# Windowed softmax plus linear attention, then top-2 mixture-of-experts feed-forward

A Trainium2 kernel in raw Bass, and a series of changes to it. Each change is traced through the code, then its result is given.

The kernel gives each engine its own instruction stream in one block, and counted semaphores are the ordering between the streams. Four groups of four 128-token chunks are normalised, projected and split into bf16 parts, with key and value projections copied from four PSUM banks into `kv_tok`. Sixteen chunks of four units each then compute window scores with their row maxima subtracted before the exponential, squared linear scores, and a running state carried from chunk to chunk. `post` runs the later stages of earlier chunks alongside: output projection, residual, second norm, gating, and a running count that gives each token its slot among the expert rows. Two extra rounds of `post` finish the last rows, and `run_steps` then applies the experts.

## The inputs

The reference program's inputs, by name, type and shape:

~~~text
L0_attn_x: float32 [2, 1024, 128]
L0_attn_norm_w: float32 [128]
L0_attn_Wq: float32 [128, 128]
L0_attn_Wk: float32 [128, 128]
L0_attn_Wv: float32 [128, 128]
L0_attn_Wqf: float32 [8, 16]
L0_attn_Wkf: float32 [8, 16]
L0_attn_Wout: float32 [256, 128]
L0_ffn_Wgate: float32 [128, 8]
L0_ffn_bgate: float32 [8]
L0_ffn_W1: float32 [8, 128, 256]
L0_ffn_b1: float32 [8, 256]
L0_ffn_W2: float32 [8, 128, 256]
L0_ffn_b2: float32 [8, 256]
L0_ffn_Wg: float32 [8, 256, 256]
L0_ffn_bg: float32 [8, 256]
L0_ffn_Wl: float32 [8, 256, 256]
L0_ffn_bl: float32 [8, 256]
L0_ffn_W3: float32 [8, 256, 128]
L0_ffn_b3: float32 [8, 128]
~~~

## The kernel

This version passes the check below. Parts that the changes do not touch are left out, as marked.

~~~python
from contextlib import ExitStack
import numpy as np
import concourse.bass as bass
from concourse import mybir
ALU = mybir.AluOpType
ACT = mybir.ActivationFunctionType
AX = mybir.AxisListType
F32 = mybir.dt.float32
BF16 = mybir.dt.bfloat16
B, T, D = 2, 1024, 128
H, HD = 16, 8
WINDOW = 64
CH = 128
NC = B * T // CH
GC = 4
NG = NC // GC
GT = GC * CH
UNITS = 4
UD = HD + 1
NF = UD * (UD + 1) // 2
FS = 48
SLOTW = 288
PR = 2 * FS
NP = H // 2
SLOTS = [(0, 2), (1, 1), (2, 0), (0, 1), (1, 0), (0, 0)]
RUNS = [(0, 0, 0, 3), (3, 0, 1, 2), (5, 0, 2, 1)]
KP = HD * len(SLOTS)
ROW_VALID, ROW_ONE = KP + WINDOW, KP + WINDOW + 1
KR = KP + WINDOW + 2
BIG = -1.0e30
E, F = 8, 256
TOPK = 2
N = B * T
REGION = N + CH
ROW = D + 2 * E
NT = TOPK * N // CH + E - 1
MORE = NT - E
RESULTS = TOPK * N
EPS_LN, EPS_RMS, EPS_LIN = 1e-5, 1e-6, 1e-6
def constants():
# ... lines 41 to 68 left out
    c["iota8"] = np.tile(np.arange(E, dtype=np.float32), (128, 1))
    c["region0"] = np.tile(np.arange(E, dtype=np.float32) * REGION, (128, 1))
# ... lines 71 to 74 left out
    pad[:, D + E:] = TOPK * N + np.arange(CH)[:, None]
    c["padrows"] = pad
    c["tiles"] = np.arange(MORE, dtype=np.float32)[None]
    bf = mybir.dt.np(BF16)
    c["before"] = np.triu(np.ones((128, 128), np.float32), 1).astype(bf)
    c["ones"] = np.ones((128, 128), np.float32).astype(bf)
    c["sums"] = sums.reshape(KR, 2 * PR).astype(bf)
    c["qrows"], c["arows"], c["krows"] = (x.reshape(KR - KP, H * CH).astype(bf) for x in (qrows, arows, krows))
    c["valid"] = valid.reshape(NC, H * CH).astype(bf)
    c["minus_ident"] = (-np.eye(128, dtype=np.float32)).astype(bf)
    return c
def build(nc, ins, con, out):
    with ExitStack() as ctx:
        sb = lambda n, s, d=F32: ctx.enter_context(nc.sbuf_tensor(n, s, d))
        sem = lambda n: ctx.enter_context(nc.semaphore(n))
        dram = lambda n, s, d=F32: nc.dram_tensor(n, s, d).ap()
        qa_parts = dram("qa_parts", (3, HD, 2, H, N), BF16)
        k_parts = dram("k_parts", (3, HD, H, WINDOW + N), BF16)
        routed = dram("routed", (E * REGION + CH, ROW))
        results = dram("results", (RESULTS, D))
        ident = sb("ident", [128, 128])
        minus_ident = sb("minus_ident", [128, 128], BF16)
        sums = sb("sums", [KR, 2, PR], BF16)
        blockdiag = sb("blockdiag", [D, D])
        state_t = sb("state_t", [128, 2 * PR])
        epslin = sb("epslin", [128, 2 * H])
        norm_w = sb("norm_w", [D, 1])
        wq = sb("wq", [D, D])
        wqT = sb("wqT", [D, D])
        wkv = sb("wkv", [D, 2, D])
        wout = sb("wout", [D, 2, D])
# ... lines 106 to 126 left out
        ks_ = sb("ks", [128, 2, 2, H, CH], BF16)
        qas, qs, as_, ks = qas_[0:KR], qas_[0:KR, :, 0], qas_[0:KR, :, 1], ks_[0:KR]
        u_tok = sb("u_tok", [CH, H, UD])
        usum = sb("usum", [CH, H])
        ut = sb("ut", [CH, H, UD])
        phik = sb("phik", [CH, 2, H, FS])
        v1 = sb("v1", [CH, 2, 2, 2, SLOTW])
        state = sb("state", [PR, 2, 2, CH])
        mrow = sb("mrow", [128, 2, 4])
        mlow = sb("mlow", [128, 2, 4], BF16)
        mhigh = mrow[:].rearrange("p b k -> p (b k)").bitcast(BF16).rearrange("p (b k z) -> p b k z", b=2, z=2)[:, :, :, 1]
        phiq = sb("phiq", [PR, 2, 4, CH])
        amat = sb("amat", [CH, 2, 4, CH])
        pmat = sb("pmat", [CH, 2, 8, WINDOW])
        linT = sb("linT", [128, 2, 2, CH])
        winT = sb("winT", [128, 2, 2, CH])
        zrec = sb("zrec", [CH, 2 * H])
        att = sb("att", [CH, 2 * H, HD])
        catT = sb("catT", [D, 3, CH])
# ... lines 146 to 201 left out
        ps = ctx.enter_context(nc.psum_tensor("ps", [128, 8, 512], F32))
        still = sb("still", [128, 512], BF16)
        SQ, ST, A, OUT0, OUT1, PHI, KV, TR = range(8)
        KV_BANKS = (OUT0, OUT1, PHI, KV)
        i_in, n_in, w_in, f_in, c_in, r_in, s_in = (sem(n) for n in ("i_in", "n_in", "w_in", "f_in", "c_in", "r_in", "s_in"))
        x_in = [sem(f"x_in{g}") for g in range(NG)]
        zeroed = sem("zeroed")
        still_ready = sem("still_ready")
        wstep, wstep_c = sem("wstep"), sem("wstep_c")
        mv_ready, ve_ready, pow_ready, rb_ready, h_ready = (sem(n) for n in ("mv_ready", "ve_ready", "pow_ready", "rb_ready", "h_ready"))
        hps_ready, hT_ready = sem("hps_ready"), sem("hT_ready")
        proj_ready, part0, rest1, part1, part2 = (sem(n) for n in ("proj_ready", "part0", "rest1", "part1", "part2"))
        kv_proj, kv_even, kv_odd = sem("kv_proj"), sem("kv_even"), sem("kv_odd")
        parts_out = [sem(f"parts_out{g}") for g in range(NG)]
        keys0_in, keys1_in, win_in, lin_in = ([sem(f"{n}{p}") for p in range(2)] for n in ("keys0_in", "keys1_in", "win_in", "lin_in"))
        sq_ready, max_done, mlow_ready = sem("sq_ready"), sem("max_done"), sem("mlow_ready")
        a_ready, square_done, amask_ready = sem("a_ready"), sem("square_done"), sem("amask_ready")
        phi_ready, phisq_done, inter_done = sem("phi_ready"), sem("phisq_done"), sem("inter_done")
        us, ut_done, v1_ready, phik_ready, cross_ready, kv_ready, state_t_ready, state_turned, state_done, state_zeroed = (sem(n) for n in ("us", "ut_done", "v1_ready", "phik_ready", "cross_ready", "kv_ready", "state_t_ready", "state_turned", "state_done", "state_zeroed"))
        st_ready, exp_done, out_ready, evac_done = sem("st_ready"), sem("exp_done"), sem("out_ready"), sem("evac_done")
        t_out, t_cat, cat_copied, wout_ready = (sem(n) for n in ("t_out", "t_cat", "cat_copied", "wout_ready"))
        den_ready, rec_ready, att_ready = (sem(n) for n in ("den_ready", "rec_ready", "att_ready"))
        xaffine, xh_ready, x1_ready, st2_done, mv2_ready, ve2_ready, rstd2_ready, h2_ready = (
            sem(n) for n in ("xaffine", "xh_ready", "x1_ready", "st2_done", "mv2_ready", "ve2_ready", "rstd2_ready", "h2_ready"))
        done = sem("done")
# ... lines 227 to 242 left out
        BETWEEN = (((12, 128), (12, 128), (6, 512), (7, 512)), ((0, 0), (6, 128), (6, 512), (0, 0)))
        TX, X2, X1, G, L, Y = SQ, ST, A, (OUT0, OUT1), (KV, TR), PHI
        def slot32(tile, h):
            lo = 128 * (h // 4 % 2) + 32 * (h % 4)
            return tile[:, h // 8, lo:lo + 32]
        def values16(tile, lo, hi):
            return tile.rearrange("p a (r x) -> p a r x", r=2)[:, :, :, 0:128].rearrange("p a r (g f) -> p a r g f", f=32)[:, :, :, :, lo:hi]
        def folded(c):
            return c % (T // CH) != T // CH - 1, c - c // (T // CH)
        def run_steps(engine, step, places=()):
            def expert_of(t):
                if t < E:
# ... lines 255 to 268 left out
        N_W, N_F, N_C, N_R, N_E = 3, 4, 3, 12, 18
        WRITES = 6
        QUARTER = 16 * len(RUNS)
        split = lambda n: ins[n].rearrange("(a e) f -> a e f", a=1).to_broadcast([128, E, ins[n].shape[1]])
        def part_of(g, t, part):
            if t == 1:
                return kp[:, part, bass.ds(g * GT + WINDOW, GT)]
            return qa[:, t // 2, part, bass.ds(g * GT, GT)]
        def half_of_results(k):
            return results[k * N:(k + 1) * N, :].rearrange("(p c) d -> p c d", p=CH)
        def positions_of(r):
            return ps[:, TR if r < NC - 3 else ST, 384:384 + 2 * E]
        def pad_regions(engine):
            engine.wait_ge(tail_ready, 1)
            for e in range(E):
                row = engine.value_load(tail_i[0:1, e:e + 1], min_val=0, max_val=E * REGION - CH)
                engine.dma_start(routed[bass.ds(row, CH), :], padrows[:]).then_inc(padded, 16)
        block = ctx.enter_context(nc.Block())
        @block.sync
        def _(sp):
            for g in range(NG):
                sp.dma_start(x_all[:, g * GC:(g + 1) * GC], x_dram[:, g * GC:(g + 1) * GC]).then_inc(x_in[g], 16)
            for dst, src in ((wfeat[:, 0, :], ins["WqfT"]), (wfeat[:, 1, :], ins["WkfT"]), (blockdiag[:], con["blockdiag"]), (wqT[:], ins["WqT"])):
                sp.dma_start(dst, src).then_inc(f_in, 16)
# ... lines 293 to 297 left out
            for dst, name in ((minus_ident, "minus_ident"), (sums, "sums"), (epslin, "epslin")):
                sp.dma_start(dst[:].rearrange("r a f -> r (a f)") if name == "sums" else dst[:], con[name]).then_inc(c_in, 16)
            def router_in():
                for dst, name in ((iota8, "iota8"), (region0, "region0"), (vals[:].rearrange("p c k w -> p (c k w)"), "vals"), (before, "before"), (ones, "ones"),
# ... lines 302 to 305 left out
                sp.dma_start(wgate[:], ins["Wgate"]).then_inc(r_in, 16)
                sp.dma_start(bgate[:], ins["bgate"].rearrange("(a e) -> a e", a=1).to_broadcast([128, E])).then_inc(r_in, 16)
            def write_parts(g):
                sp.wait_ge(part2, 3 * (g + 1))
                for p in range(3):
# ... lines 311 to 313 left out
                    sp.dma_start(k_parts[2 - p, :, :, lo:WINDOW + (g + 1) * GT].rearrange("d h t -> h d t"),
                                 kp[:, p, lo:WINDOW + (g + 1) * GT]).then_inc(parts_out[g], 16)
            def load_queries(c, p, a, landed):
                for s, qp, kpp, n in RUNS:
                    sp.dma_start(qas[HD * s:HD * (s + n), p, a],
                                 qa_parts[qp:qp + n, :, a, :, c * CH:(c + 1) * CH].rearrange("s d h t -> (s d) h t")).then_inc(landed, 16)
            def load_keys(c, p, w, landed):
                for s, qp, kpp, n in RUNS:
                    lo = c * CH + w * WINDOW
                    sp.dma_start(ks[HD * s:HD * (s + n), p, w],
                                 k_parts[kpp:kpp + n, :, :, lo:lo + CH].rearrange("s d h t -> (s d) h t")).then_inc(landed, 16)
# ... lines 325 to 401 left out
        def _(pe):
            mm = nc.tensor.matmul
            def keep_running(times, cols):
                for _ in range(times):
                    mm(ps[:, PHI, 0:cols], still[:, 0:128], still[:, 0:cols], start=True, stop=True)
            def weights_folded():
                pe.wait_ge(f_in, 16 * N_F)
                mm(ps[:, KV, 0:D], wfeat[:, 0, :], wfeat[:, 1, :], start=True, stop=True).then_inc(wstep, 1)
                pe.wait_ge(wstep_c, 1)
                mm(ps[:, PHI, 0:D], wqT[:], mblk[:], start=True, stop=True).then_inc(wstep, 1)
            def transposes(g):
                pe.wait_ge(h_ready, g + 1)
                if not isinstance(g, int) or g:
                    pe.wait_ge(hT_ready, g)
                for cc in range(GC):
                    t = nc.tensor.transpose(ps[:, TR, cc * CH:(cc + 1) * CH], h_tok[:, cc, :], ident[:])
                t.then_inc(hps_ready, 1)
            def group(g, last):
                pe.wait_ge(hT_ready, g + 1)
                if not g:
                    pe.wait_ge(w_in, 16 * N_W)
                for t, w in enumerate((wq[:], wkv[:, 0, :], wa[:])):
                    if not isinstance(g, int) or g:
                        pe.wait_ge(rest1, 3 * (g - 1) + t + 1)
                    if not g and t == 2:
                        weights_folded()
                        pe.wait_ge(wstep_c, 2)
                    mm(ps[:, SQ + t, :], w, hT[:, bass.ds(g * GT + WINDOW, GT)], start=True, stop=True).then_inc(proj_ready, 1)
                if not last:
                    transposes(g + 1)
                for cc in range(GC):
                    bank, lo = KV_BANKS[cc], g * GT + cc * CH
                    if g:
                        pe.wait_ge((kv_even, kv_odd)[cc % 2], (GC * (g - 1) + cc) // 2 + 1)
                    mm(ps[:, bank, 0:2 * D], hT[:, lo + WINDOW:lo + WINDOW + CH], wkv[:].rearrange("p a d -> p (a d)"),
                       start=True, stop=True)
                    mm(ps[:, bank, 2 * D:3 * D], hT[:, lo:lo + CH], wkv[:, 1, :],
                       start=True, stop=True).then_inc(kv_proj, 1)
            pe.wait_ge(still_ready, 1)
            keep_running(18, 512)
# ... lines 442 to 444 left out
            for g in range(NG):
                group(g, g == NG - 1)
            pe.wait_ge(kv_even, NC // 2)
            pe.wait_ge(kv_odd, NC // 2)
            pe.wait_ge(rest1, 3 * NG)
            pe.wait_ge(c_in, 16 * N_C)
            def positions(r):
                pe.wait_ge(r_member, r + 1)
                at = positions_of(r)
                mm(at[:, 0:E], before[:], member[:], start=True, stop=True)
                mm(at[:, E:2 * E], ones[:], member[:], start=True, stop=True).then_inc(pos_ready, 1)
            def post(c, u, p):
                has = [0 <= c - k < NC for k in range(4)]
                if c == 1 and u == 0:
                    pe.wait_ge(r_in, 16 * N_R)
                if u == 0 and has[1]:
                    pe.wait_ge(evac_done, 2 * c)
                    if c < NC and folded(c - 1)[0]:
                        pe.wait_ge(state_done, folded(c - 1)[1] + 1)
                    if c > 1:
                        pe.wait_ge(x1_ready, c - 1)
                    if c > 2:
                        pe.wait_ge(r_logit, c - 2)
                    for k in range(2):
                        nc.tensor.transpose(ps[:, TR, k * CH:(k + 1) * CH], linT[:, 1 - p, k, :], ident[:])
                    for k in range(2):
                        t = nc.tensor.transpose(ps[:, TR, (2 + k) * CH:(3 + k) * CH], winT[:, 1 - p, k, :], ident[:])
                    t.then_inc(t_out, 1)
                if u == 1 and (has[1] or has[2]):
                    if has[1]:
                        pe.wait_ge(att_ready, c)
                    else:
                        pe.wait_ge(x1_ready, NC)
                        pe.wait_ge(r_logit, c - 2)
                    if has[3] and c - 3 < NC - 2:
                        positions(c - 3)
                    if has[1]:
                        for k in range(2):
                            t = nc.tensor.transpose(ps[:, TR, k * CH:(k + 1) * CH], att[:, k * H:(k + 1) * H].rearrange("p h d -> p (h d)"), ident[:])
                    if has[2]:
                        pe.wait_ge(h2_ready, c - 1)
                        t = nc.tensor.transpose(ps[:, TR, 2 * CH:3 * CH], h2[:, p, :], ident[:])
                    t.then_inc(t_cat, 1)
                if u == 2 and (has[1] or has[2]):
                    pe.wait_ge(cat_copied, c)
                    if has[3] and c < NC:
                        pe.wait_ge(r_count, c - 2)
                    if has[1]:
                        mm(ps[:, TR, 384:384 + D], catT[:, 0, :], wout[:, 0, :], start=True, stop=False)
                        t = mm(ps[:, TR, 384:384 + D], catT[:, 1, :], wout[:, 1, :], start=False, stop=True)
                    if has[2]:
                        t = mm(ps[:, TR, 0:E], catT[:, 2, :], wgate[:], start=True, stop=True)
                    t.then_inc(wout_ready, 1)
                if u == 3 and has[2] and c >= NC:
                    pe.wait_ge(r_count, c - 2)
                    positions(c - 2)
            def window_scores(n, u, p, i):
                if u == 0:
                    pe.wait_ge(keys0_in[p], (QUARTER + 16 * (1 - p)) * (i + 1))
                    pe.wait_ge(win_in[p], QUARTER * (i + 1))
                if not isinstance(n, int) or n:
                    pe.wait_ge(max_done, n)
                j, hf = u // 2, u % 2
                for hh in range(8):
                    h = 8 * hf + hh
                    r = WINDOW * (hh % 2)
                    t = mm(ps[r:r + WINDOW, SQ, (hh // 2) * CH:(hh // 2 + 1) * CH], qs[:, p, h, j * WINDOW:(j + 1) * WINDOW],
                           ks[:, p, j, h, :], start=True, stop=True)
                t.then_inc(sq_ready, 1)
            def linear_scores(n, u, p):
                if u == 0:
# ... lines 516 to 528 left out
            def chunk(c, p, i):
                later, kf = folded(c)
                for u in range(UNITS):
                    n = c * UNITS + u
                    j, hf, pair = u // 2, u % 2, n // 2
                    if u < 3:
                        window_scores(n + 1, u + 1, p, i)
                    elif c < NC - 1:
                        window_scores(n + 1, 0, 1 - p, i + p)
                    if c and u:
                        post(c, u, p)
                    if later and u == 3:
                        pe.wait_ge(state_t_ready, kf + 1)
                        if c:
                            pe.wait_ge(x1_ready, c)
                        if c > 1:
                            pe.wait_ge(r_logit, c - 1)
                        for a in range(2):
                            t = nc.tensor.transpose(ps[0:PR, TR, a * CH:(a + 1) * CH], state_t[:, a * PR:(a + 1) * PR], ident[:])
                        t.then_inc(state_turned, 1)
                    pe.wait_ge(mlow_ready, n + 1)
                    if n:
                        pe.wait_ge(exp_done, n)
                    for hh in range(8):
                        h = 8 * hf + hh
                        mm(ps[:, ST, hh * WINDOW:(hh + 1) * WINDOW], ks[:, p, j, h, :], qs[:, p, h, j * WINDOW:(j + 1) * WINDOW],
                           start=(hh == 0), stop=False, skip_group_check=True)
                    for pr in range(4):
                        for part in (mhigh, mlow):
                            t = mm(ps[:, ST, pr * CH:(pr + 1) * CH], part[:, u % 2, pr:pr + 1].to_broadcast([128, 128]), minus_ident[:],
                                   start=False, stop=part is mlow, skip_group_check=True)
                    t.then_inc(st_ready, 1)
                    if c and u == 0:
                        post(c, u, p)
                    if u < 3:
                        linear_scores(n + 1, u + 1, p)
                    elif c < NC - 1:
                        linear_scores(n + 1, 0, 1 - p)
                    bank = OUT0 + pair % 2
                    if u % 2 == 0:
# ... lines 569 to 571 left out
                        if c % (T // CH):
                            pe.wait_ge(state_done, folded(c - 1)[1] + 1)
                        elif c:
                            pe.wait_ge(state_zeroed, 1)
# ... lines 576 to 606 left out
            for c in range(NC, NC + 2):
                for u in range(UNITS):
                    post(c, u, c % 2)
                    keep_running(*BETWEEN[c - NC][u])
            pe.wait_ge(x1_ready, NC)
            pe.wait_ge(r_count, NC)
            keep_running(30, 512)
            pe.wait_ge(e_in, 16 * N_E)
            def flat(ap):
                return ap.rearrange("p a f -> p (a f)")
            def step(j, k, turn, expert):
# ... lines 618 to 643 left out
                if on(2):
                    pe.wait_ge(xin_ready[(k + 2) % 4], 16 * (turn(2) + 1))
                    if j > -2:
                        pe.wait_ge(xT_copied, j + 2)
                    nc.tensor.transpose(ps[:, TX, 0:CH], xin[:, (k + 2) % 4, 0:D], ident[:]).then_inc(tx_ready, 1)
                if on(0):
                    q = k % 2
# ... lines 651 to 669 left out
        def _(act):
            a_ = nc.scalar.activation
            act.dma_start(ident[:], con["ident"]).then_inc(i_in, 16)
            act.dma_start(norm_w[:], ins["norm_w"].rearrange("(d a) -> d a", a=1)).then_inc(n_in, 16)
            for dst, src in ((wq[:], ins["Wq"]), (wkv[:, 0, :], ins["Wk"]), (wkv[:, 1, :], ins["Wv"])):
                act.dma_start(dst, src).then_inc(w_in, 16)
            act.wait_ge(n_in, 16)
            def normed(g):
                act.wait_ge(hps_ready, g + 1)
                a_(hT[:, bass.ds(g * GT + WINDOW, GT)], ps[:, TR, :], ACT.Copy, scale=norm_w[:, 0:1]).then_inc(hT_ready, 1)
            def group(g, last):
                for t in range(3):
                    if not g and t == 2:
                        act.wait_ge(wstep, 2)
                        nc.scalar.mul(wa[:], ps[:, PHI, 0:D], 0.5).then_inc(wstep_c, 1)
                    act.wait_ge(proj_ready, 3 * g + t + 1)
                    a_(part_of(g, t, 0), ps[:, SQ + t, :], ACT.Copy, scale=float(HD) ** -0.5 if t == 0 else 1.0).then_inc(part0, 1)
                for t in range(3):
                    act.wait_ge(rest1, 3 * g + t + 1)
                    nc.scalar.copy(part_of(g, t, 1), rest[:, t, :]).then_inc(part1, 1)
                if not last:
                    normed(g + 1)
                for cc in range(0, GC, 2):
                    act.wait_ge(kv_proj, g * GC + cc + 1)
                    nc.scalar.copy(kv_tok[:, g * GC + cc].rearrange("p w d -> p (w d)"), ps[:, KV_BANKS[cc], 0:3 * D]).then_inc(kv_even, 1)
            normed(0)
            for g in range(NG):
                group(g, g == NG - 1)
            def gap_exp(r):
                act.wait_ge(r_top, r + 1)
                a_(egap[:], top[:, 0:1], ACT.Exp, scale=-1.0, bias=top[:, 1:2]).then_inc(r_egap, 1)
            def post(c, u):
                has = [0 <= c - k < NC for k in range(4)]
                if u == 0 and has[3] and c - 3 < NC - 2:
                    gap_exp(c - 3)
                if u == 0 and has[1]:
                    if c > 1:
                        act.wait_ge(x1_ready, c - 1)
                    a_(xh[:], x_all[:, c - 1, :], ACT.Identity, scale=xscale[:, c - 1:c], bias=xbias[:, c - 1:c]).then_inc(xh_ready, 1)
                if u == 1 and (has[1] or has[2]):
                    lo, hi = (0 if has[1] else 2), (3 if has[2] else 2)
                    act.wait_ge(t_cat, c)
                    nc.scalar.copy(catT[:, lo:hi].rearrange("p k t -> p (k t)"), ps[:, TR, lo * CH:hi * CH]).then_inc(cat_copied, 1)
                if u == 3 and has[2] and c >= NC:
                    gap_exp(c - 2)
            def squares(n, u):
                act.wait_ge(a_ready, n + 1)
                if not isinstance(n, int) or n > 1:
                    act.wait_ge(out_ready, n - 1)
                a_(amat[:, u % 2].rearrange("p g t -> p (g t)"), ps[:, A, :], ACT.Square).then_inc(square_done, 1)
                if u % 2 == 0:
                    act.wait_ge(phi_ready, n // 2 + 1)
                    a_(phiq[:, n // 2 % 2].rearrange("p g t -> p (g t)"), ps[0:PR, PHI, :], ACT.Square).then_inc(phisq_done, 1)
            def chunk(c, p):
                later, kf = folded(c)
                for u in range(UNITS):
                    n = c * UNITS + u
                    pair = n // 2
                    if c:
                        post(c, u)
                    act.wait_ge(st_ready, n + 1)
                    a_(pmat[:, u % 2].rearrange("p g t -> p (g t)"), ps[:, ST, :], ACT.Exp).then_inc(exp_done, 1)
                    if later and u == 2:
                        act.wait_ge(kv_ready, 2 * kf + 2)
                        if kf:
                            act.wait_ge(state_turned, kf)
                        nc.scalar.copy(state_t[:], ps[:, KV, 0:2 * PR]).then_inc(state_t_ready, 1)
                    if later and u == 3:
                        act.wait_ge(state_turned, kf + 1)
                        if c:
                            act.wait_ge(inter_done, 2 * c)
                        nc.scalar.copy(state[:, (c + 1) % 2].rearrange("p a x -> p (a x)"), ps[0:PR, TR, 0:2 * CH]).then_inc(state_done, 1)
                    if c < NC - 1 or u < 3:
                        squares(n + 1, (u + 1) % 4)
                    if u % 2:
                        bank, a = OUT0 + pair % 2, u // 2
                        act.wait_ge(out_ready, n + 1)
                        if c > 1:
                            act.wait_ge(t_out, c - 1)
                        nc.scalar.copy(linT[:, p, a, :], ps[:, bank, 0:CH])
                        nc.scalar.copy(winT[:, p, :, a * WINDOW:(a + 1) * WINDOW],
                                       ps[:, bank, CH:2 * CH].rearrange("p (k t) -> p k t", k=2)).then_inc(evac_done, 1)
# ... lines 752 to 759 left out
            def step(j, k, turn, expert):
# ... lines 761 to 768 left out
                if on(2):
                    act.wait_ge(tx_ready, j + 3)
                    if j >= 0:
                        act.wait_ge(x1w_ready, j + 1)
                    nc.scalar.copy(xT[:, k % 2, :], ps[:, TX, 0:CH]).then_inc(xT_copied, 1)
                if on(0):
                    act.wait_ge(meta_copied, j + 1)
# ... lines 776 to 787 left out
            for g in range(NG):
                act.dma_start(res[1][:, g * GC:(g + 1) * GC], half_of_results(1)[:, g * GC:(g + 1) * GC]).then_inc(res_in[g], 16)
        @block.vector
        def _(dve):
            v = nc.vector
            v.memset(still[:], 0.0).then_inc(still_ready, 1)
            v.memset(hT[:, 0:WINDOW], 0.0).then_inc(settled, 1)
            var = mv[:, :, 1]
            def statistics(g):
# ... lines 797 to 807 left out
            def residual_affine():
                dve.wait_ge(pow_ready, NG + 1)
                v.scalar_tensor_tensor(out=xbias[:], in0=mv[:, :, 0], scalar=-1.0, in1=rstd[:], op0=ALU.mult, op1=ALU.mult)
                v.tensor_scalar(xscale[:], rstd[:], 1.0, None, ALU.add).then_inc(xaffine, 1)
            def weights_masked():
                dve.wait_ge(f_in, 16 * N_F)
                dve.wait_ge(wstep, 1)
                v.tensor_tensor(mblk[:], ps[:, KV, 0:D], blockdiag[:], ALU.mult).then_inc(wstep_c, 1)
# ... lines 816 to 842 left out
            def group(g, last):
                if not last:
                    rows(g + 1)
                for t in range(3):
                    if not g and t == 1:
                        weights_masked()
                    dve.wait_ge(part0, 3 * g + t + 1)
                    if t == 0 and g:
                        dve.wait_ge(part2, 3 * g)
                    v.scalar_tensor_tensor(out=rest[:, t, :], in0=ps[:, SQ + t, :], scalar=float(HD) ** -0.5 if t == 0 else 1.0,
                                           in1=part_of(g, t, 0), op0=ALU.mult, op1=ALU.subtract).then_inc(rest1, 1)
                dve.wait_ge(part1, 3 * g + 1)
                v.tensor_tensor(part_of(g, 0, 2), rest[:, 0, :], part_of(g, 0, 1), ALU.subtract).then_inc(part2, 1)
                for cc in range(1, GC, 2):
                    dve.wait_ge(kv_proj, g * GC + cc + 1)
                    v.tensor_copy(kv_tok[:, g * GC + cc].rearrange("p w d -> p (w d)"), ps[:, KV_BANKS[cc], 0:3 * D]).then_inc(kv_odd, 1)
# ... lines 859 to 869 left out
            def weights_row(r):
                n, b = r + 1, r % 2
                dve.wait_ge(r_egap, n)
                v.tensor_scalar(wsum[:], egap[:], 1.0, None, ALU.add).then_inc(r_ws, 1)
                dve.wait_ge(r_ws, n)
                v.reciprocal(vals[:, r, 0, 0:1], wsum[:]).then_inc(r_w, 1)
                dve.wait_ge(r_w, n)
                v.tensor_tensor(vals[:, r, 1, 0:1], vals[:, r, 0, 0:1], egap[:], ALU.mult).then_inc(r_w2, 1)
                dve.wait_ge(r_w2, n)
                v.tensor_tensor(parts2[:], onehot[:].rearrange("p k (a e) -> p k a e", a=1).to_broadcast([CH, 2, 2, E]),
                                vals[:, r].to_broadcast([CH, 2, 2, E]), ALU.mult).then_inc(r_tmp, 1)
                dve.wait_ge(r_tmp, n)
                if r > 1:
                    dve.wait_ge(scattered[b], 32 * (r // 2))
                v.tensor_tensor(routed_row[:, b, D:].rearrange("p (w e) -> p w e", w=2), parts2[:, 0], parts2[:, 1], ALU.add).then_inc(r_row, 1)
            def places_and_row(r):
                n, b = r + 1, r % 2
                dve.wait_ge(pos_ready, n)
                v.tensor_tensor(place[:], positions_of(r)[:, 0:E], count[:], ALU.add).then_inc(r_place, 1)
                dve.wait_ge(r_egap, n)
                v.tensor_scalar(wsum[:], egap[:], 1.0, None, ALU.add).then_inc(r_ws, 1)
                dve.wait_ge(r_place, n)
                v.tensor_tensor(placed[:], onehot[:], place[:].rearrange("p (a e) -> p a e", a=1).to_broadcast([CH, 2, E]),
                                ALU.mult).then_inc(r_placed, 1)
                dve.wait_ge(r_ws, n)
                v.reciprocal(vals[:, r, 0, 0:1], wsum[:]).then_inc(r_w, 1)
                dve.wait_ge(r_placed, n)
                v.tensor_reduce(slotf[:], placed[:], AX.X, ALU.add).then_inc(r_slotf, 1)
                dve.wait_ge(r_w, n)
                v.tensor_tensor(vals[:, r, 1, 0:1], vals[:, r, 0, 0:1], egap[:], ALU.mult).then_inc(r_w2, 1)
                dve.wait_ge(r_slotf, n)
                dve.wait_ge(scattered[b], 32 * (r // 2))
                v.tensor_copy(slot[:, b, :], slotf[:]).then_inc(r_slot, 1)
                dve.wait_ge(r_w2, n)
                v.tensor_tensor(parts2[:], onehot[:].rearrange("p k (a e) -> p k a e", a=1).to_broadcast([CH, 2, 2, E]),
                                vals[:, r].to_broadcast([CH, 2, 2, E]), ALU.mult).then_inc(r_tmp, 1)
                v.tensor_tensor(count[:], positions_of(r)[:, E:2 * E], count[:], ALU.add).then_inc(r_count, 1)
                dve.wait_ge(r_tmp, n)
                v.tensor_tensor(routed_row[:, b, D:].rearrange("p (w e) -> p w e", w=2), parts2[:, 0], parts2[:, 1], ALU.add).then_inc(r_row, 1)
            def places(r):
                n = r + 1
                dve.wait_ge(pos_ready, n)
                v.tensor_tensor(place[:], positions_of(r)[:, 0:E], count[:], ALU.add).then_inc(r_place, 1)
                dve.wait_ge(r_place, n)
                v.tensor_tensor(count[:], positions_of(r)[:, E:2 * E], count[:], ALU.add).then_inc(r_count, 1)
                v.tensor_tensor(placed[:], onehot[:], place[:].rearrange("p (a e) -> p a e", a=1).to_broadcast([CH, 2, E]),
                                ALU.mult).then_inc(r_placed, 1)
                dve.wait_ge(r_placed, n)
                v.tensor_reduce(slotf[:], placed[:], AX.X, ALU.add).then_inc(r_slotf, 1)
                dve.wait_ge(r_slotf, n)
                if r > 1:
                    dve.wait_ge(scattered[r % 2], 32 * (r // 2))
                v.tensor_copy(slot[:, r % 2, :], slotf[:]).then_inc(r_slot, 1)
            def post(c, u, p, i):
# ... lines 924 to 953 left out
                if u == 2 and (has[1] or has[2]):
# ... lines 955 to 957 left out
                    if has[2]:
                        v.tensor_tensor(logit[:], ps[:, TR, 0:E], bgate[:], ALU.add).then_inc(r_logit, 1)
                    if has[1]:
                        dve.wait_ge(xh_ready, c)
                        v.tensor_tensor(xc, ps[:, TR, 384:384 + D], xh[:], ALU.add).then_inc(x1_ready, 1)
                    if has[2]:
                        dve.wait_ge(r_logit, n)
                        if c > 2:
                            dve.wait_ge(r_egap, n - 1)
                        v.max(top[:], logit[:]).then_inc(r_top, 1)
                    if has[1]:
                        dve.wait_ge(x1_ready, c)
                        v.bn_stats(st2[:], xc).then_inc(st2_done, 1)
                    if has[2]:
# ... lines 972 to 984 left out
                    if has[2]:
                        dve.wait_ge(r_idxf, n)
                        if c > 2:
                            dve.wait_ge(r_placed, n - 1)
                            dve.wait_ge(r_row, n - 1)
                        v.tensor_tensor(onehot[:], iota8[:].rearrange("p (a e) -> p a e", a=1).to_broadcast([CH, 2, E]),
                                        topf[:].to_broadcast([CH, 2, E]), ALU.is_equal).then_inc(r_oh, 1)
                        dve.wait_ge(r_oh, n)
                        if c > 2:
                            dve.wait_ge(pos_ready, n - 1)
                        v.tensor_tensor(member[:], onehot[:, 0], onehot[:, 1], ALU.add).then_inc(r_member, 1)
                if u == 3 and c == NC + 1:
                    places_and_row(c - 2)
            def maxima(n, b):
                dve.wait_ge(sq_ready, n + 1)
                if n > 1:
                    dve.wait_ge(st_ready, n - 1)
                v.tensor_reduce(mrow[:, b], ps[:, SQ, :].rearrange("p (a k) -> p a k", k=CH), AX.X, ALU.max).then_inc(max_done, 1)
                dve.wait_ge(max_done, n + 1)
                v.tensor_tensor(mlow[:, b], mrow[:, b], mhigh[:, b], ALU.subtract).then_inc(mlow_ready, 1)
            def chunk(c, p, i):
                later, kf = folded(c)
                for u in range(UNITS):
                    n = c * UNITS + u
                    if n < UNITS * NC - 1:
                        maxima(n + 1, (u + 1) % 2)
                    if c:
                        post(c, u, p, i)
                    if u == 1 and c < NC - 1:
                        key_features(c + 1, 1 - p)
# ... lines 1015 to 1021 left out
            def link(t):
                links[0] += 1
                t.then_inc(tab, 1)
                dve.wait_ge(tab, links[0])
            dve.wait_ge(r_count, NC)
            v.scalar_tensor_tensor(out=tail_i[:], in0=region0[0:1, :], scalar=float(CH), in1=count[0:1, :],
                                   op0=ALU.add, op1=ALU.max).then_inc(tail_ready, 1)
# ... lines 1029 to 1047 left out
            def flat(ap):
                return ap.rearrange("p a f -> p (a f)")
# ... lines 1050 to 1099 left out
        def _(pool):
# ... lines 1101 to 1114 left out
            for g in range(NG):
                for t in range(1, 3):
                    pool.wait_ge(part1, 3 * g + t + 1)
                    q.tensor_tensor(part_of(g, t, 2), rest[:, t, :], part_of(g, t, 1), ALU.subtract).then_inc(part2, 1)
                if g == 0:
                    q.tensor_scalar(vareps[:, 0, :], mv[:, :, 1], EPS_LN, None, ALU.add).then_inc(rb_ready, 1)
                    pool.wait_ge(rb_ready, 1)
                    q.tensor_tensor(rstd[:], vareps[:, 0, :], minus_half[:], ALU.pow).then_inc(pow_ready, 1)
            def cross_products(c, p, part):
                if part == 0:
                    pool.wait_ge(us, folded(c)[1] * 2 + 1)
                at = UD
                for dl in range(1, UD):
# ... lines 1128 to 1133 left out
            def values(c, p):
                if c > 1:
                    pool.wait_ge(out_ready, UNITS * (c - 1))
                if c < 2:
                    pool.wait_ge(kv_even, (NC if c else GC) // 2)
                    pool.wait_ge(kv_odd, (NC if c else GC) // 2)
                for w in range(2):
                    t = q.tensor_copy(values16(v1[:, p, w], 0, HD), kv_tok[:, c, 2 - w, :].rearrange("p (a r g d) -> p a r g d", a=2, r=2, g=4))
                t.then_inc(v1_ready, 1)
            def scatter(b, k):
                q.indirect_dma_start(routed, bass.IndirectOffsetOnAxis(slot[:, b, k:k + 1], 0), routed_row[:, b, :], None).then_inc(scattered[b], 16)
            def stage(r):
                if r > 1:
                    pool.wait_ge(scattered[r % 2], 32 * (r // 2))
                pool.wait_ge(h2_ready, r + 1)
                q.tensor_copy(routed_row[:, r % 2, 0:D], h2[:, r % 2, :]).then_inc(staged, 1)
            def scatter_first(r):
                pool.wait_ge(r_slot, r + 1)
                pool.wait_ge(r_row, r + 1)
                pool.wait_ge(staged, r + 1)
                if r == 0:
                    pool.wait_ge(first_padded, 16)
                scatter(r % 2, 0)
            def post(c, u, p, i):
                has = [0 <= c - k < NC for k in range(4)]
                if u == 0 and 0 <= c - 4 < NC - 3:
                    scatter(p, 1)
                if u == 1 and has[3] and c - 3 < NC - 2:
                    stage(c - 3)
                if u == 3 and has[1]:
                    pool.wait_ge(ve2_ready, c)
                    q.tensor_tensor(rstd2[:], ve2[:], minus_half[:, 0:1], ALU.pow).then_inc(rstd2_ready, 1)
                if u == (2 if c == NC else 3) and has[3] and c - 3 < NC - 2:
                    scatter_first(c - 3)
                if u == 3 and c == NC:
                    scatter(1 - p, 1)
                if u == 3 and has[2] and c >= NC:
                    stage(c - 2)
                    scatter_first(c - 2)
                    scatter(p, 1)
            def chunk(c, p, i):
                for u in range(UNITS):
                    n = c * UNITS + u
                    pool.wait_ge(square_done, n + 1)
                    q.affine_select(out=amat[:, u % 2], in_=amat[:, u % 2], compare_op=ALU.is_ge, fill=0.0, base=0,
                                    pattern=[[0, 4], [1, CH]], channel_multiplier=-1).then_inc(amask_ready, 1)
                    if u >= 2 and c < NC - 1 and folded(c + 1)[0]:
                        cross_products(c + 1, 1 - p, u - 2)
                    if u == 1 and c < NC - 1:
                        values(c + 1, 1 - p)
                    if u == 0 and c == T // CH - 1:
                        pool.wait_ge(inter_done, 2 * c)
                        q.memset(state[:, (c + 1) % 2], 0.0).then_inc(state_zeroed, 1)
                    if c:
                        post(c, u, p, i)
# ... lines 1189 to 1199 left out
            def step(j, k, turn, expert):
# ... lines 1201 to 1205 left out
                if 0 <= j - 1 < NT:
                    m = (k + 3) % 4
                    pool.wait_ge(y_weighted, j)
                    q.indirect_dma_start(results, bass.IndirectOffsetOnAxis(mrowid[:, m:m + 1], 0), yw[:, m, :], None,
                                         bounds_check=RESULTS - 1, oob_is_err=False).then_inc(y_out[m], 16)
            run_steps(pool, step, (1,))
_NAMES = {"x": "L0_attn_x", "norm_w": "L0_attn_norm_w", "Wq": "L0_attn_Wq", "Wk": "L0_attn_Wk", "Wv": "L0_attn_Wv", "Wout": "L0_attn_Wout",
          **{n: "L0_ffn_" + n for n in ("Wgate", "bgate", "W1", "W2", "Wg", "Wl", "W3", "b3")}}
def kernel(**inputs):
# ... lines 1215 to 1218 left out
    arrays["WqfT"] = np.ascontiguousarray(np.tile(np.transpose(inputs["L0_attn_Wqf"]), (1, H)))
    arrays["WkfT"] = np.ascontiguousarray(np.tile(np.transpose(inputs["L0_attn_Wkf"]), (1, H)))
# ... lines 1221 to 1226 left out
    for group, aps, pre in ((arrays, ins, "in_"), (con, cin, "const_")):
        for k, a in group.items():
            feed[pre + k] = a
            aps[k] = nc.dram_tensor(pre + k, a.shape, mybir.dt.from_np(a.dtype), kind="ExternalInput").ap()
    out = nc.dram_tensor("out", (B, T, D), F32, kind="ExternalOutput").ap()
# ... lines 1232 to 1235 left out
~~~

## The check

Each version is built for the chip and then run in the instruction-level simulator with its race detector on. The run must end, and the outputs must be finite and agree with the reference within bounds. A version can fail by a data race (a PSUM bank conflict among them), a semaphore race, a deadlock, NaN or inf, wrong values, a read of memory that it has not written, or a refusal by the build. The simulator fills memory that was never written with NaN and refuses most reads of bytes that still belong to an earlier tile.

## Change 1, to the kernel above

~~~diff
--- before.py
+++ after.py
@@ -81,7 +81,7 @@
     c["sums"] = sums.reshape(KR, 2 * PR).astype(bf)
     c["qrows"], c["arows"], c["krows"] = (x.reshape(KR - KP, H * CH).astype(bf) for x in (qrows, arows, krows))
     c["valid"] = valid.reshape(NC, H * CH).astype(bf)
-    c["minus_ident"] = (-np.eye(128, dtype=np.float32)).astype(bf)
+    c["minus_ident"] = -np.concatenate([np.eye(WINDOW, dtype=np.float32)] * 2).astype(bf)
     return c
 def build(nc, ins, con, out):
     with ExitStack() as ctx:
@@ -93,7 +93,7 @@
         routed = dram("routed", (E * REGION + CH, ROW))
         results = dram("results", (RESULTS, D))
         ident = sb("ident", [128, 128])
-        minus_ident = sb("minus_ident", [128, 128], BF16)
+        minus_ident = sb("minus_ident", [128, WINDOW], BF16)
         sums = sb("sums", [KR, 2, PR], BF16)
         blockdiag = sb("blockdiag", [D, D])
         state_t = sb("state_t", [128, 2 * PR])
@@ -133,7 +133,7 @@
         v1 = sb("v1", [CH, 2, 2, 2, SLOTW])
         state = sb("state", [PR, 2, 2, CH])
         mrow = sb("mrow", [128, 2, 4])
-        mlow = sb("mlow", [128, 2, 4], BF16)
+        modd = sb("modd", [128, 2, 4], BF16)
         mhigh = mrow[:].rearrange("p b k -> p (b k)").bitcast(BF16).rearrange("p (b k z) -> p b k z", b=2, z=2)[:, :, :, 1]
         phiq = sb("phiq", [PR, 2, 4, CH])
         amat = sb("amat", [CH, 2, 4, CH])
@@ -214,7 +214,7 @@
         kv_proj, kv_even, kv_odd = sem("kv_proj"), sem("kv_even"), sem("kv_odd")
         parts_out = [sem(f"parts_out{g}") for g in range(NG)]
         keys0_in, keys1_in, win_in, lin_in = ([sem(f"{n}{p}") for p in range(2)] for n in ("keys0_in", "keys1_in", "win_in", "lin_in"))
-        sq_ready, max_done, mlow_ready = sem("sq_ready"), sem("max_done"), sem("mlow_ready")
+        sq_ready, max_done, modd_ready, mstack_ready = sem("sq_ready"), sem("max_done"), sem("modd_ready"), sem("mstack_ready")
         a_ready, square_done, amask_ready = sem("a_ready"), sem("square_done"), sem("amask_ready")
         phi_ready, phisq_done, inter_done = sem("phi_ready"), sem("phisq_done"), sem("inter_done")
         us, ut_done, v1_ready, phik_ready, cross_ready, kv_ready, state_t_ready, state_turned, state_done, state_zeroed = (sem(n) for n in ("us", "ut_done", "v1_ready", "phik_ready", "cross_ready", "kv_ready", "state_t_ready", "state_turned", "state_done", "state_zeroed"))
@@ -459,8 +459,6 @@
                     pe.wait_ge(r_in, 16 * N_R)
                 if u == 0 and has[1]:
                     pe.wait_ge(evac_done, 2 * c)
-                    if c < NC and folded(c - 1)[0]:
-                        pe.wait_ge(state_done, folded(c - 1)[1] + 1)
                     if c > 1:
                         pe.wait_ge(x1_ready, c - 1)
                     if c > 2:
@@ -539,24 +537,20 @@
                         post(c, u, p)
                     if later and u == 3:
                         pe.wait_ge(state_t_ready, kf + 1)
-                        if c:
-                            pe.wait_ge(x1_ready, c)
-                        if c > 1:
-                            pe.wait_ge(r_logit, c - 1)
                         for a in range(2):
-                            t = nc.tensor.transpose(ps[0:PR, TR, a * CH:(a + 1) * CH], state_t[:, a * PR:(a + 1) * PR], ident[:])
+                            t = nc.tensor.transpose(ps[0:PR, OUT0, (2 + a) * CH:(3 + a) * CH], state_t[:, a * PR:(a + 1) * PR], ident[:])
                         t.then_inc(state_turned, 1)
-                    pe.wait_ge(mlow_ready, n + 1)
+                    pe.wait_ge(mstack_ready, n + 1)
                     if n:
                         pe.wait_ge(exp_done, n)
                     for hh in range(8):
                         h = 8 * hf + hh
                         mm(ps[:, ST, hh * WINDOW:(hh + 1) * WINDOW], ks[:, p, j, h, :], qs[:, p, h, j * WINDOW:(j + 1) * WINDOW],
                            start=(hh == 0), stop=False, skip_group_check=True)
-                    for pr in range(4):
-                        for part in (mhigh, mlow):
-                            t = mm(ps[:, ST, pr * CH:(pr + 1) * CH], part[:, u % 2, pr:pr + 1].to_broadcast([128, 128]), minus_ident[:],
-                                   start=False, stop=part is mlow, skip_group_check=True)
+                    for hh in range(8):
+                        t = mm(ps[:, ST, hh * WINDOW:(hh + 1) * WINDOW],
+                               (modd if hh % 2 else mhigh)[:, u % 2, hh // 2:hh // 2 + 1].to_broadcast([128, 128]), minus_ident[:],
+                               start=False, stop=True, skip_group_check=True)
                     t.then_inc(st_ready, 1)
                     if c and u == 0:
                         post(c, u, p)
@@ -738,7 +732,7 @@
                         act.wait_ge(state_turned, kf + 1)
                         if c:
                             act.wait_ge(inter_done, 2 * c)
-                        nc.scalar.copy(state[:, (c + 1) % 2].rearrange("p a x -> p (a x)"), ps[0:PR, TR, 0:2 * CH]).then_inc(state_done, 1)
+                        nc.scalar.copy(state[:, (c + 1) % 2].rearrange("p a x -> p (a x)"), ps[0:PR, OUT0, 2 * CH:4 * CH]).then_inc(state_done, 1)
                     if c < NC - 1 or u < 3:
                         squares(n + 1, (u + 1) % 4)
                     if u % 2:
@@ -1001,7 +995,10 @@
                     dve.wait_ge(st_ready, n - 1)
                 v.tensor_reduce(mrow[:, b], ps[:, SQ, :].rearrange("p (a k) -> p a k", k=CH), AX.X, ALU.max).then_inc(max_done, 1)
                 dve.wait_ge(max_done, n + 1)
-                v.tensor_tensor(mlow[:, b], mrow[:, b], mhigh[:, b], ALU.subtract).then_inc(mlow_ready, 1)
+                v.tensor_copy(modd[WINDOW:, b], mhigh[WINDOW:, b]).then_inc(modd_ready, 1)
+                v.tensor_tensor(modd[0:WINDOW, b], mrow[WINDOW:, b], mhigh[WINDOW:, b], ALU.subtract).then_inc(modd_ready, 1)
+                dve.wait_ge(modd_ready, 2 * n + 2)
+                v.tensor_tensor(mhigh[WINDOW:, b], mrow[0:WINDOW, b], mhigh[0:WINDOW, b], ALU.subtract).then_inc(mstack_ready, 1)
             def chunk(c, p, i):
                 later, kf = folded(c)
                 for u in range(UNITS):
~~~

The change packs the maxima's high and low parts into partition halves of `mhigh` and `modd`, halves `minus_ident`, and moves the state transposes from `TR` to `OUT0`. Two things are to be checked: whether every read of the original `mrow` and `mhigh` values precedes their overwriting, and whether the transposes into `OUT0` and their copy to `state` stay clear of that bank's other uses.

`mhigh` is a view of the upper 16 bits of each `mrow` word, so the write to `mhigh[WINDOW:, b]` changes `mrow[WINDOW:, b]`. Two earlier instructions read those rows, the `tensor_copy` and the first subtract, and each raises `modd_ready`. Call n brings it to 2n + 2, the awaited value. The last subtract reads rows 0 to 63, which it does not write. The tensor engine waits for `mstack_ready` n + 1, and the reduce that refills the same `b` waits for that unit's `st_ready`. So every read precedes its overwrite, and the stacked identities add high and low per head.

Units 0 and 1 use `OUT0`; at `u == 1` the scalar engine evacuates its columns 0 to 255. The `state_t` copy follows at `u == 2` in a queue that the Trainium skill's PSUM page calls strict FIFO, and the transposes into columns 256 to 511 wait for its `state_t_ready`.

The copy to `state` waits for `state_turned` kf + 1. Unit 3 outputs into `OUT1`, and the next chunk's unit 0 waits for `state_done` kf + 1. The bank's uses are ordered, and the dropped waits guarded `TR`, which the state transposes have left.

Verdict: it passes the check.

Result: the version passed the check.

## Change 2, to the kernel above

~~~diff
--- before.py
+++ after.py
@@ -993,8 +993,9 @@
                         if c > 2:
                             dve.wait_ge(pos_ready, n - 1)
                         v.tensor_tensor(member[:], onehot[:, 0], onehot[:, 1], ALU.add).then_inc(r_member, 1)
-                if u == 3 and c == NC + 1:
-                    places_and_row(c - 2)
+                if u == 3 and has[2] and c >= NC:
+                    places(c - 2)
+                    weights_row(c - 2)
             def maxima(n, b):
                 dve.wait_ge(sq_ready, n + 1)
                 if n > 1:
@@ -1165,8 +1166,8 @@
                     q.tensor_tensor(rstd2[:], ve2[:], minus_half[:, 0:1], ALU.pow).then_inc(rstd2_ready, 1)
                 if u == (2 if c == NC else 3) and has[3] and c - 3 < NC - 2:
                     scatter_first(c - 3)
-                if u == 3 and c == NC:
-                    scatter(1 - p, 1)
+                    if c == NC:
+                        scatter(1 - p, 1)
                 if u == 3 and has[2] and c >= NC:
                     stage(c - 2)
                     scatter_first(c - 2)
~~~

The change replaces the vector engine's `places_and_row` call with `places` and `weights_row` for both chunks from `NC` on, and moves one Pool `scatter` from `u == 3` to `u == 2`. Two things are to be checked: whether rows `NC - 2` and `NC - 1` each pass through `places` and `weights_row` exactly once, and whether `slot` and `routed_row` are complete when the moved `scatter` reads them.

In the kernel above, `pe.wait_ge(r_count, c - 2)` at `c == NC + 1` asks for 15 before `positions(15)`, and only that call brings `pos_ready` to the 16 for which `places_and_row(15)` waits. So fifteen rows, up to row 14, are already counted ahead of that call. The diff replaces that call alone. The new condition also holds at `c == NC`, where it adds `places(14)` and `weights_row(14)`: row 14 passes twice, row 15 once.

The moved `scatter` takes row 13's buffer, directly behind `scatter_first(13)`. That has waited for `r_slot`, `r_row` and `staged` at 14, and one `tensor_copy` fills both columns of `slot`. Its operands are complete.

Of row 14's two passes, the first raises `r_place` to 15. The second writes `place` again, but its `dve.wait_ge(r_place, n)` with n = 15 is already met. The multiply into `placed` then reads `place` with no semaphore behind the new write, and the Trainium skill's VectorE page says that the engine's drain does not order such a read. `count` also takes row 14 twice.

Verdict: it fails with a data race.

Result: the version failed with a data race.

~~~text
RaceCondition: Single-core race (core 0)
READ(place) without proper synchronization with prior op WRITE(place) which is DVE instruction #634, but this READ is only synchronized with DVE instructions through #631.
Prior Instruction I-10754 : DVE TensorTensor wait:S[pos_ready]>=15 out=[dt.float32@place_set:[[8, 128], [1, 8]]] in=[dt.float32@ps_set+896:[[4096, 128], [1, 8]], dt.float32@count_set:[[8, 128], [1, 8]]] op=AluOpType.add  update:S[r_place]++1
Current Instruction I-10758 : DVE TensorTensor wait:S[r_place]>=15 out=[dt.float32@placed_set:[[16, 128], [1, 16]]] in=[dt.float32@onehot_set:[[16, 128], [1, 16]], dt.float32@place_set:[[8, 128], [0, 2], [1, 8]]] op=AluOpType.mult  update:S[r_placed]++1
~~~

## Change 3, to the kernel above

~~~diff
--- before.py
+++ after.py
@@ -496,7 +496,8 @@
                         t = mm(ps[:, TR, 0:E], catT[:, 2, :], wgate[:], start=True, stop=True)
                     t.then_inc(wout_ready, 1)
                 if u == 3 and has[2] and c >= NC:
-                    pe.wait_ge(r_count, c - 2)
+                    if has[1]:
+                        pe.wait_ge(x1_ready, c)
                     positions(c - 2)
             def window_scores(n, u, p, i):
                 if u == 0:
@@ -691,7 +692,7 @@
                     normed(g + 1)
                 for cc in range(0, GC, 2):
                     act.wait_ge(kv_proj, g * GC + cc + 1)
-                    nc.scalar.copy(kv_tok[:, g * GC + cc].rearrange("p w d -> p (w d)"), ps[:, KV_BANKS[cc], 0:3 * D]).then_inc(kv_even, 1)
+                    nc.scalar.copy(kv_tok[:, g * GC + cc].rearrange("p w d -> p (w d)"), ps[:, OUT0, 0:3 * D]).then_inc(kv_even, 1)
             normed(0)
             for g in range(NG):
                 group(g, g == NG - 1)
~~~

The change replaces the `r_count` wait before the late `positions` call with an `x1_ready` wait when `has[1]` holds, and makes the scalar engine's `kv_tok` copies read `OUT0`. Two things are to be checked: whether `positions` writes only after the preceding row's sums in `ST` have been read, and whether each `kv_even` copy reads the bank that holds its chunk's projection.

At `c == NC` the wait becomes `x1_ready` 16; at `c == NC + 1`, `has[1]` is false and no wait stands directly before `positions(15)`. `x1_ready` counts residual sums, whereas `r_count` counted the reads of the position sums, so that explicit guard is gone. These calls lie in the last two rounds of `post`. The copies run in the groups, before the first chunk, and are met first.

`KV_BANKS` is `(OUT0, OUT1, PHI, KV)`, and the scalar engine copies `cc` 0 and 2. The projection of `cc` 2 is in `PHI`, so reading `OUT0` puts another chunk's values into `kv_tok`.

The read also outlives the bank's guard. In group 1 the copies of chunks 4 and 6 are the third and fourth increments of `kv_even`, and both now read `OUT0`. In group 2 the matmul of `cc` 0 writes `OUT0` after waiting for `kv_even` (4 * 1 + 0) // 2 + 1 = 3. That covers chunk 4's copy but not chunk 6's; `hT_ready` 3 comes from `normed(2)`, issued before both copies. Chunk 6's read of `OUT0` and this write are unordered on one bank.

Verdict: it fails with a data race.

Result: the version failed with a data race.

~~~text
PsumBankConflict: PSUM bank conflict (core 0): PE WRITE(ps) and the earlier Activation READ(ps) both use PSUM bank 3, partitions 0-31, and nothing orders them: the earlier instruction is Activation instruction #25 and engine PE is only synchronized with Activation instructions through #24. Two engines may not access one 2048-byte PSUM bank within the same 32-partition quadrant at the same time, reads included and whether or not their bytes overlap (here partitions 0-127 on Activation and 0-127 on PE): the bank is one single-ported RAM per partition and the hardware does not arbitrate. On trn2 the NEFF runs to completion and NRT reports TRAINIUM_NC_ERROR_TYPE_PSUM_COLLISION (NRT_EXEC_COMPLETED_WITH_ERR, code 1004), a colliding read can return corrupted data and a colliding Activation or DVE write is mostly dropped; measured for every pairing of a PE write, an Activation read or write and a DVE read or write in one block, clean across quadrants and across banks. Order the two with a semaphore wait, or put them on different banks. (neuron-cc's scheduler fences such pairs, in a pass concourse does not run; Tile serializes the accesses to each PSUM bank.)
[cut]
~~~
